# A change to a kernel

A Trainium2 kernel in raw Bass. Each change is traced through the code before it is run; then its result is given, and at the end why.

## The inputs

From the reference program:

~~~python
kernel_name = 'mk_gps_d1_gnn_r8_b4d0e2'
~~~

The reference program's inputs, by name, type and shape:

~~~text
x: float32 [1250, 1024]
src: int32 [20000]
dst: int32 [20000]
L0_gnn_W_self0: float32 [1024, 1024]
L0_gnn_W_neigh0: float32 [1024, 1024]
L0_gnn_b0: float32 [1024]
L0_gnn_W_self1: float32 [1024, 1024]
L0_gnn_W_neigh1: float32 [1024, 1024]
L0_gnn_b1: float32 [1024]
L0_mix_w_qkv: float32 [1024, 3072]
L0_mix_w_out: float32 [1024, 1024]
L0_mix_b_out: float32 [1024]
L0_mix_proj: float32 [16, 64, 256]
L0_ffn_w1: float32 [512, 1024]
L0_ffn_conv_w: float32 [512, 1, 3]
L0_ffn_conv_b: float32 [512]
L0_ffn_w2: float32 [1024, 512]
~~~

## The kernel

This version passes the check below. Parts that the changes do not touch are left out, as marked.

~~~python
from contextlib import ExitStack
import concourse.bass as bass
from concourse import mybir
F32 = mybir.dt.float32
F32R = mybir.dt.float32r
BF16 = mybir.dt.bfloat16
I32 = mybir.dt.int32
ALU = mybir.AluOpType
ACT = mybir.ActivationFunctionType
AX_X = mybir.AxisListType.X
ds = bass.ds
N, D, E = 1250, 1024, 20000
P = 128
M = 125
NT = N // M
M_EVEN = 112
KC = D // P
CT = 3
CW = 418
WIDTH = (CW, CW, N - 2 * CW)
BANK = 512
EPS_LN = 1e-5
W = 25
NW = N // W
GROUPS = ((0, 15), (15, 35), (35, NW))
WC = NT * W
EC = 4
# ... lines 28 to 34 left out
PW = 256
HID = 512
HC = HID // P
EPS_Q = 1e-5
PAIRS = NT // 2
# ... lines 40 to 60 left out
class Pool:
    def __init__(self, nc, stack, tag):
        self.nc, self.stack, self.tag, self.sems = nc, stack, tag, []
# ... lines 64 to 68 left out
    def psum(self, name, shape, dt=F32):
        return self.stack.enter_context(self.nc.psum_tensor(f"{self.tag}_{name}", shape, dt))
    def bank(self, name):
        return self.psum(name, [P, BANK])
    def sem(self, name):
        self.sems.append(self.nc.alloc_semaphore(name=f"{self.tag}_{name}"))
        return self.sems[-1]
# ... lines 76 to 81 left out
def spread_dma(engine, to, what, sem):
    engine.dma_start(to[0:M_EVEN], what[0:M_EVEN]).then_inc(sem, 16)
    engine.dma_start(to[M_EVEN:M], what[M_EVEN:M]).then_inc(sem, 16)
# ... lines 85 to 88 left out
def cols(t, off=0):
    return slice(t * CW + off, t * CW + off + WIDTH[t])
def exact_product(pe, out, pairs):
    for n, (lh, ll, rh, rl) in enumerate(pairs):
        first, final = n == 0, n == len(pairs) - 1
        pe.matmul(out, lh, rh, start=first, stop=False)
        pe.matmul(out, lh, rl, start=False, stop=False)
        last = pe.matmul(out, ll, rh, start=False, stop=final)
    return last
def stage_nodes(nc, space, x, edges_dram, w_v, w_next, ident, ident_b, ones_r, xT_hi, xT_lo, adj, x_all, wide, v_dram):
# ... lines 99 to 101 left out
    with ExitStack() as stack:
# ... lines 103 to 126 left out
        edges = space.sb("edges", [P, 2, NW, EC], I32)
# ... lines 128 to 139 left out
        bank = [m.bank(f"bank{i}") for i in range(4)]
# ... lines 141 to 163 left out
        v_out = [m.sem(f"v_out{i}") for i in range(2)]
# ... lines 165 to 549 left out
        def _(pe):
# ... lines 551 to 600 left out
            nc.tensor.matmul(ps_sum[:, 0:NW + 4], ones_r[0:M, :].bitcast(F32), part[0:M, :],
# ... lines 602 to 610 left out
            with pe.If(every > 0):
                pe.wait_ge(window_kept, NW)
                pe.sem_inc(all_kept, 2)
                with pe.Fori(0, NW // 2) as q:
                    for i in range(2):
# ... lines 616 to 619 left out
                            group(i, base + g * (2 * GC), False, False)
                        group(i, base + (ER - 2 * GC), False, True)
                        pe.wait_ge(all_hot_used, base + (ER + 2 * GC))
                        pe.sem_inc(all_done, 1)
        return m, m.hand_over([*v_out, v_last_out])
def stage_sage0(nc, space, before, w_neigh, w_self, bias, ffn_w1T, ffn_w2T, xT_hi, xT_lo, adj, adj_dram, wide, inv_col,
                ident, ones_r, unit_w, hT_hi_dram, hT_lo_dram, w1T_dram, w2T_dram, w_next):
    with ExitStack() as stack:
        m = Pool(nc, stack, "sage0")
        wide_hi, wide_lo, wide_raw = wide
        wn_hi, wn_lo, wn_raw = (t[:, :, PW:2 * PW] for t in wide)
        ws_hi, ws_lo, ws_raw = ([t[:, :, s * P:(s + 1) * P] for s in range(2)] for t in wide)
        p_hi = space.sb("p_hi", [P, NT, PW], F32R)
# ... lines 633 to 642 left out
        raw_f = space.sb("raw_f", [P, D], F32)
        next_hi, next_lo, next_raw = (t[:, :, PW:PW + P] for t in wide)
        tern = space.sb("tern", [P, D], BF16)
        totals = space.sb("totals", [P, 2, 4], F32)
        total = space.sb("total", [P, 2], F32)
        scale = space.sb("scale", [P, 2], F32)
        ps_p = [m.bank(f"ps_p{i}") for i in range(2)]
        ps_s = [m.bank(f"ps_s{t}") for t in range(CT)]
        ps_n = [m.bank(f"ps_n{t}") for t in range(CT)]
        bias_in = m.sem("bias_in")
        adj_out = m.sem("adj_out")
        deg_added = m.sem("deg_added")
        deg_hi_ready = m.sem("deg_hi_ready")
# ... lines 656 to 673 left out
        pre_ready = m.sem("pre_ready")
        h_hi_ready = m.sem("h_hi_ready")
        h_ready = m.sem("h_ready")
# ... lines 677 to 682 stand in the diff
        total_summed = m.sem("total_summed")
        scale_ready = m.sem("scale_ready")
        rounded = m.sem("rounded")
# ... lines 686 to 689 left out
        block = stack.enter_context(nc.Block())
        NF_PAN, NCH = D // P, D // PW
        WS_AFTER = (4, 7)
        PIECES = [(ffn_w1T[2 * i * P:2 * (i + 1) * P, :], w1T_dram[:, 2 * i:2 * i + 2, :], HID, 0) for i in range(4)]
        PIECES += [(ffn_w2T[i * P:(i + 1) * P, :], w2T_dram[:, i:i + 1, :], D, 1) for i in range(4)]
        @block.sync
        def _(sp):
# ... lines 697 to 711 left out
            for f in range(NF_PAN):
# ... lines 713 to 728 left out
                if f == NF_PAN - 2:
                    sp.wait_ge(p_done, NCH * NT)
                    sp.dma_start(next_raw, panel(w_next, 0)).then_inc(next_in, 16)
                for t in range(CT):
                    sp.wait_ge(h_hi_ready, f * CT + t + 1)
                    sp.dma_start(hT_hi_dram[f * P:(f + 1) * P, cols(t)], h_hi[:, t, 0:WIDTH[t]].bitcast(F32)).then_inc(h_out[t], 16)
                    sp.wait_ge(h_ready, f * CT + t + 1)
                    sp.dma_start(hT_lo_dram[f * P:(f + 1) * P, cols(t)], h_lo[:, t, 0:WIDTH[t]].bitcast(F32)).then_inc(h_out[t], 16)
# ... lines 737 to 793 left out
        def _(dve):
# ... lines 795 to 799 left out
            def keep_p(n):
                dve.wait_ge(p_hi_ready, n + 1)
                nc.vector.tensor_tensor(p_lo[0:M, n % NT, :], ps_p[n % 2][0:M, 0:PW], p_hi[0:M, n % NT, :].bitcast(F32),
                                        ALU.subtract).then_inc(p_ready, 1)
            def add_degrees(a):
                if a > 1:
                    dve.wait_ge(deg_added, a - 1)
                nc.vector.tensor_tensor(deg[0:M, :], adj[0:M, 0, :].bitcast(F32) if a == 1 else deg[0:M, :],
                                        adj[0:M, a, :].bitcast(F32), ALU.add).then_inc(deg_added, 1)
# ... lines 809 to 815 left out
            def step():
                dve.wait_ge(total_summed, 1)
                link(nc.vector.tensor_scalar(unit_w[:, :], ps_p[1][:, 300:302], 1.0 / (HID * D), EPS_Q, ALU.mult, ALU.max))
                nc.vector.reciprocal(scale[:, :], unit_w[:, :]).then_inc(scale_ready, 1)
            def before_relu(f, t):
# ... lines 821 to 828 left out
                if f:
                    dve.wait_ge(h_out[t], 32 * f)
                nc.vector.scalar_tensor_tensor(pre[:, t, wide_t], ps_s[t][:, wide_t], b_col[:, f:f + 1],
                                               mean[:, n % 2, wide_t], ALU.add, ALU.add).then_inc(pre_ready, 1)
            def low_part(f, t):
# ... lines 834 to 836 left out
                nc.vector.scalar_tensor_tensor(h_lo[:, t, wide_t], pre[:, t, wide_t], 0.0, h_hi[:, t, wide_t].bitcast(F32),
                                               ALU.max, ALU.subtract).then_inc(h_ready, 1)
            for f in range(NF_PAN):
# ... lines 840 to 846 left out
                if f == 0:
                    dve.wait_ge(deg_hi_ready, 1)
                    nc.vector.tensor_tensor(deg_lo[0:M, :], deg[0:M, :], deg_hi[0:M, :].bitcast(F32),
                                            ALU.subtract).then_inc(deg_lo_ready, 1)
# ... lines 851 to 853 left out
                if f == 0:
                    dve.wait_ge(bias_in, 16)
                    for t in range(CT):
                        dve.wait_ge(deg_ready, t + 1)
                        nc.vector.tensor_scalar(inv_row[:, cols(t)], ps_n[t][:, 0:WIDTH[t]], 1.0, None, ALU.max).then_inc(clamped, 1)
                    for t in range(CT):
                        dve.wait_ge(clamped, t + 1)
                        nc.vector.reciprocal(inv_row[:, cols(t)], inv_row[:, cols(t)]).then_inc(inv_ready, 1)
                    dve.wait_ge(inv_ready, CT)
                if f >= 4:
                    clip(2 * f - 8)
# ... lines 865 to 871 stand in the diff
                else:
                    for t in range(CT):
# ... lines 874 to 878 left out
                if f % 2 == 0 and f // 2 + 1 < NCH:
                    dve.wait_ge(wn_hi_ready, f // 2 + 1)
                    nc.vector.tensor_tensor(wn_lo, wn_raw, wn_hi.bitcast(F32), ALU.subtract).then_inc(wn_ready, 1)
                if f == 0:
                    dve.wait_ge(col_ready, 1)
                    nc.vector.tensor_copy(inv_col[0:M, :], ps_p[0][0:M, 300:300 + NT]).then_inc(col_kept, 1)
        @block.tensor
        def _(pe):
# ... lines 887 to 912 left out
            for f in range(NF_PAN):
# ... lines 914 to 916 left out
                for t in range(CT):
# ... lines 918 to 921 left out
                    exact_product(pe, ps_s[t][:, 0:WIDTH[t]],
                                  [(ws_hi[f % 2][:, k, :], ws_lo[f % 2][:, k, :], xT_hi[:, k, cols(t)], xT_lo[:, k, cols(t)])
                                   for k in range(KC)]).then_inc(s_done, 1)
                if f == 3:
                    pe.wait_ge(total_ready, 1)
                    pe.wait_ge(p_ready, 2 * NT)
                    nc.tensor.matmul(ps_p[1][:, 300:302], ones_r[:, :].bitcast(F32), total[:, :],
# ... lines 929 to 931 left out
                for t in range(CT):
# ... lines 933 to 936 left out
                    for a in range(NT):
                        at = slice(f % 2 * P, (f % 2 + 1) * P)
                        pe.matmul(ps_n[t][:, 0:WIDTH[t]], p_hi[0:M, a, at], adj[0:M, a, cols(t)],
                                  start=(a == 0), stop=False)
                        last = pe.matmul(ps_n[t][:, 0:WIDTH[t]], p_lo[0:M, a, at], adj[0:M, a, cols(t)],
                                         start=False, stop=(a == NT - 1))
# ... lines 943 to 948 stand in the diff
VW = HD + 2
PAIR = 2 * M
STEPS = NT // 2
EPS_Z = 1e-6
FILL = 6
EARLY = 3
ADJ_EARLY = 2
def stage_attention(nc, space, before, w_qkv, proj, xT_hi, xT_lo, ident, v_dram, oT_hi_dram, oT_lo_dram,
                    hT_hi_dram, hT_lo_dram, next_raw, w_next, wn_hi, wn_lo, p_parts, v_out, h_out, k_first, adj,
                    adj_dram):
    with ExitStack() as stack:
        m = Pool(nc, stack, "att")
        raw = {n: space.sb(f"raw_{n}", [P, KC, P], F32) for n in "qk"}
        w_hi = {n: space.sb(f"w{n}_hi", [P, KC, P], F32R) for n in "qk"}
        w_lo = {n: space.sb(f"w{n}_lo", [P, KC, P], F32R) for n in "qk"}
# ... lines 964 to 980 left out
        pj_hi = space.sb("pj_hi", [P, 2 * NF], F32R)
        pj_lo = space.sb("pj_lo", [P, 2 * NF], F32R)
        neg_max = space.sb("neg_max", [P, 2, 2], F32)
        den = space.sb("den", [P, 2, PAIR], F32)
        att = space.sb("att", [P, PAIR], F32)
        ps_g = [m.psum(f"ps_g{i}", [P, BANK]) for i in range(2)]
        ps_z = [m.psum(f"ps_z{i}", [P, BANK]) for i in range(2)]
        ps_t = [m.psum(f"ps_t{i}", [P, BANK]) for i in range(2)]
        ps_kv = m.psum("ps_kv", [P, BANK])
        ps_o = m.psum("ps_o", [P, BANK])
        m.take(v_out)
        m.take(h_out)
        raw_in = {n: m.sem(f"raw_{n}_in") for n in "qkvp"}
        adj_in = [m.sem(f"adj_in{i}") for i in range(ADJ_EARLY)]
# ... lines 995 to 1004 left out
        g_done = {n: m.sem(f"{n}_done") for n in "qk"}
        t_hi_ready = {n: m.sem(f"{n}T_hi_ready") for n in "qk"}
        t_ready = {n: m.sem(f"{n}T_ready") for n in "qk"}
        z_done = m.sem("z_done")
# ... lines 1009 to 1024 left out
        o_kept = m.sem("o_kept")
# ... lines 1026 to 1029 left out
        att_out = m.sem("att_out")
# ... lines 1031 to 1036 left out
        BANKS = {"q": ((0, "k", 0, 2), (1, "k", 0, 3), (0, "q", 0, 1)),
                 "k": ((1, "q", -1, 2), (0, "q", -1, 3), (1, "k", 0, 1))}
        @block.sync
        def _(sp):
            def load_w(n, hp):
                sp.dma_start(raw[n][:, :, :], panel(w_qkv[:, OFF[n] * D:(OFF[n] + 1) * D], hp)).then_inc(raw_in[n], 16)
            def load_p(hp):
                for r in HALVES:
                    sp.dma_start(raw_p[r, :].rearrange("d (h f) -> d h f", h=2),
                                 proj[ds(hp * 2, 2), :, :].rearrange("h d f -> d h f")).then_inc(raw_in["p"], 16)
            def store(hp, s):
                sp.wait_ge(att_split, hp * STEPS + (s + 2))
                sp.dma_start(oT_hi_dram[ds(hp * P, P), s * PAIR:(s + 1) * PAIR], att_hi[:, :].bitcast(F32)).then_inc(att_out, 16)
                sp.dma_start(oT_lo_dram[ds(hp * P, P), s * PAIR:(s + 1) * PAIR], att_lo[:, :].bitcast(F32)).then_inc(att_out, 16)
# ... lines 1051 to 1055 left out
            for i, stores in enumerate((3 * NT // 2, 3 * NT // 2 - 1, 1)):
                sp.wait_ge(v_out[i], 16 * stores)
            load_v(0)
            load_w("k", 1)
            sp.dma_start(next_raw[:, :, :], panel(w_next, 0, PW)).then_inc(next_in, 16)
            for hp in range(HP):
                if hp + 1 < HP:
# ... lines 1063 to 1071 left out
                if hp + 2 < HP:
                    sp.wait_ge(w_ready["k"], hp + 2)
                    load_w("k", hp + 2)
                if hp == HP - 1:
                    for c in range(CT):
                        sp.wait_ge(h_out[c], 32 * KC)
                    for c in range(CT):
                        sp.wait_ge(g_done["q"], hp * CT + (c + 1))
                        for part, dram in ((xT_hi, hT_hi_dram), (xT_lo, hT_lo_dram)):
# ... lines 1081 to 1086 stand in the diff
                sp.wait_ge(h_in[c], 32)
        @block.gpsimd
        def _(pool):
# ... lines 1090 to 1092 left out
            def split_att(hp, s):
                n = hp * STEPS + s
# ... lines 1095 to 1099 left out
                pool.wait_ge(att_out, 32 * (n + 1))
                nc.gpsimd.tensor_copy(att_hi[:, :], att[:, :]).then_inc(att_hi_ready, 1)
                pool.wait_ge(att_hi_ready, n + 1)
                nc.gpsimd.tensor_tensor(att_lo[:, :], att[:, :], att_hi[:, :].bitcast(F32),
                                        ALU.subtract).then_inc(att_split, 1)
            def split_v(hp):
# ... lines 1106 to 1109 left out
                nc.gpsimd.tensor_tensor(v_lo[0:M, :, :, 0:HD], raw_v[0:M, :, :, :], v_hi[0:M, :, :, 0:HD].bitcast(F32),
                                        ALU.subtract).then_inc(v_ready, 1)
            def split_k(hp, t):
                if t % 2 == 0:
# ... lines 1114 to 1116 left out
                    pool.wait_ge(k_even_ready, hp * STEPS + (t // 2 + 1))
                else:
                    pool.wait_ge(k_odd_ready, hp * STEPS + (t // 2 + 1))
                nc.gpsimd.tensor_tensor(k_lo[0:M, t % 2, :], feat[0:M, t % 2, :], k_hi[0:M, t % 2, :].bitcast(F32),
                                        ALU.subtract).then_inc(k_ready, 1)
            pool.sem_inc(k_ready, 2)
            pool.sem_inc(att_split, 1)
            pool.sem_inc(att_out, 32)
# ... lines 1125 to 1127 left out
            pool.wait_ge(g_done["k"], CT)
            split_w("k", 1)
            for hp in range(HP):
                for s in range(STEPS):
# ... lines 1132 to 1135 left out
                if hp + 1 < HP:
                    pool.wait_ge(g_done["q"], hp * CT + CT)
                    split_w("q", hp + 1)
                    split_v(hp + 1)
                if hp == HP - 1:
                    pool.wait_ge(next_in, 16)
                    for n in "qk":
                        pool.wait_ge(w_ready[n], HP)
                    nc.gpsimd.tensor_copy(wn_hi[:, :, :], next_raw[:, :, :]).then_inc(wn_hi_ready, 1)
                for s in (0, 1):
                    split_att(hp, s)
                if hp + 2 < HP:
                    pool.wait_ge(g_done["k"], hp * CT + 2 * CT)
# ... lines 1149 to 1158 stand in the diff
                act.wait_ge(g_done[n], hp * CT + (t + 1))
                for h, r in enumerate(HALVES):
                    nc.scalar.copy(headT[n][h][r, cols(t)], ps_g[BANKS[n][t][0]][r, 0:WIDTH[t]]).then_inc(t_hi_ready[n], 1)
# ... lines 1162 to 1202 left out
            def keep_out(hp, s):
# ... lines 1204 to 1210 left out
                nc.scalar.activation(den[HD:P, n % 2, :], ps_o[0:HD, PAIR:2 * PAIR], ACT.Copy,
                                     bias=EPS_Z).then_inc(o_kept, 1)
# ... lines 1213 to 1368 left out
        def _(pe):
            def gemm(n, hp, first, count, start_up=False):
                hi, lo = k_first if start_up else (w_hi[n], w_lo[n])
                for u in range(first, first + count):
                    t, k = divmod(u, KC)
                    bank, whose, ahead, c = BANKS[n][t]
                    if u == 0:
                        pe.wait_ge(w_ready[n], hp + 1)
                    if k == 0 and not (start_up and whose == "q"):
                        pe.wait_ge(t_ready[whose], hp * (2 * CT) + 2 * (ahead * CT + c))
                    out = ps_g[bank][:, 0:WIDTH[t]]
                    pe.matmul(out, hi[:, k, :], xT_hi[:, k, cols(t)], start=(k == 0), stop=False)
                    pe.matmul(out, hi[:, k, :], xT_lo[:, k, cols(t)], start=False, stop=False)
                    last = pe.matmul(out, lo[:, k, :], xT_hi[:, k, cols(t)], start=False, stop=(k == KC - 1))
                    if k == KC - 1:
                        last.then_inc(g_done[n], 1)
# ... lines 1385 to 1419 left out
            def multiply(hp, s):
# ... lines 1421 to 1424 left out
                if hp or s:
                    pe.wait_ge(o_kept, hp * STEPS + s)
# ... lines 1427 to 1437 left out
            def fill(t, first, end):
                if first == 0:
                    if t == 0:
                        pe.wait_ge(wn_ready, 1)
                        pe.wait_ge(t_ready["q"], HP * 2 * CT)
                    pe.wait_ge(h_in[((t + 1) * M - 1) // CW], 32)
                    if t >= 2:
                        pe.wait_ge(p_ready, t - 1)
                out = ps_g[t % 2][0:M, 0:PW]
                for k in range(first, end):
                    pe.matmul(out, xT_hi[:, k, tile(t)], wn_hi[:, k, :], start=(k == 0), stop=False)
                    pe.matmul(out, xT_hi[:, k, tile(t)], wn_lo[:, k, :], start=False, stop=False)
                    last = pe.matmul(out, xT_lo[:, k, tile(t)], wn_hi[:, k, :], start=False, stop=(k == KC - 1))
                if end == KC:
                    last.then_inc(p_done, 1)
            def pair(hp, last=False):
# ... lines 1454 to 1472 left out
                for s in range(STEPS):
# ... lines 1474 to 1480 left out
                    else:
                        turn_q(hp, 2 * s - 2)
# ... lines 1483 to 1489 stand in the diff
                    if s >= 2:
                        multiply(hp, s - 2)
# ... lines 1492 to 1511 stand in the diff
                adj_dram, att_out, adj_in, p_parts, oT_hi_dram, oT_lo_dram, out_parts, out_raw, o_first):
    with ExitStack() as stack:
        m = Pool(nc, stack, "sage1")
        mean = space.sb("mean", [P, 2, PW], F32)
        mid = space.sb("mid", [P, 2, PW], F32)
        bias2 = space.over("bias2", "mean", [P, D], F32)
        bias = space.sb("bias", [P, D], F32)
        x_in = space.sb("x_in", [P, 2, PW], F32)
        ps_p = [m.bank(f"ps_p{i}") for i in range(2)]
        ps_a = [m.bank(f"ps_a{i}") for i in range(2)]
        ps_s = [m.bank(f"ps_s{i}") for i in range(2)]
        m.take([att_out])
        m.take(adj_in)
        adj_in = adj_in + [m.sem(f"adj_in{i}") for i in range(ADJ_EARLY, PAIRS)]
# ... lines 1526 to 1535 left out
        mid_out = [m.sem(f"mid_out{i}") for i in range(2)]
# ... lines 1537 to 1543 left out
        out_ready = m.sem("out_ready")
        o_in = m.sem("o_in")
        block = stack.enter_context(nc.Block())
# ... lines 1547 to 1553 left out
        def _(sp):
            def load_w(n, j):
                sp.dma_start(raw[n][:, :, :], panel(w_neigh if n == "n" else w_self, j, PW)).then_inc(raw_in[n], 16)
            def load_o(t):
                for i, dram in enumerate((oT_hi_dram, oT_lo_dram)):
                    sp.dma_start(o_first[t][:, i, :, :].bitcast(F32), dram[:, tile(t)].rearrange("(c p) n -> p c n", p=P)
                                 ).then_inc(o_in, 16)
            def load_base(t, j):
                sp.dma_start(x_in[0:M, t % 2, :], x[tile(t), ds(j * PW, PW)]).then_inc(base_in[t % 2], 16)
            sp.sem_inc(raw_in["n"], 16)
            load_w("s", 0)
            for v, to in ((b_graph, bias), (b_out, bias2)):
                sp.dma_start(to[:, :], v.rearrange("(a n) -> a n", a=1).to_broadcast([P, D])).then_inc(bias_in, 16)
# ... lines 1567 to 1572 left out
            def step(j, last=False):
                if last:
                    sp.wait_ge(att_out, 32 * HP * STEPS + 32)
                    sp.wait_ge(w_ready["n"], NPAN)
                    sp.dma_start(out_raw[0][:, :, :], panel(w_out, 0, PW)).then_inc(out_in[0], 16)
                    sp.wait_ge(w_ready["s"], NPAN)
                    sp.dma_start(out_raw[1][:, :, :], panel(w_out, 1, PW)).then_inc(out_in[1], 16)
                for t in range(NT):
                    if not last and t == NEXT_AFTER:
                        load_next(j)
                    if last and t == 3:
                        sp.wait_ge(out_hi_ready, 1)
                        sp.wait_ge(out_ready, 1)
# ... lines 1586 to 1648 left out
        def _(dve):
# ... lines 1650 to 1653 left out
            def step(j, first=0, last=False):
                for t in range(first, NT):
                    dve.wait_ge(p_hi_ready, j * NT + (t + 1))
                    nc.vector.tensor_tensor(p_lo[t], ps_p[t % 2][0:M, 0:PW], p_hi[t].bitcast(F32),
                                            ALU.subtract).then_inc(p_ready, 1)
                    if t == S_AFTER:
                        split_w("s", j)
                for t in range(NT):
# ... lines 1662 to 1674 left out
                    dve.wait_ge(mid_out[t % 2], j * (16 * NT // 2) + 16 * (t // 2 + 1))
                    nc.vector.tensor_tensor(mid[0:M, t % 2, :], ps_s[t % 2][0:M, 0:PW], mean[0:M, t % 2, :],
                                            ALU.add).then_inc(mid_ready, 1)
                    if last and t in SPLIT_AFTER:
                        i = SPLIT_AFTER.index(t)
                        dve.wait_ge(out_hi_ready, i + 1)
                        nc.vector.tensor_tensor(out_parts[:, i, 1, :, :], out_raw[i][:, :, :],
                                                out_parts[:, i, 0, :, :].bitcast(F32), ALU.subtract).then_inc(out_ready, 1)
            dve.sem_inc(p_ready, 2 + FILL)
            dve.sem_inc(mid_ready, 2)
            for i in range(2):
                dve.sem_inc(mid_out[i], 16)
            dve.sem_inc(w_ready["n"], 1)
# ... lines 1688 to 1692 left out
        def _(pe):
            def dense(out, n, t):
                return exact_product(pe, out, [(hT_hi[:, k, tile(t)], hT_lo[:, k, tile(t)], w_hi[n][:, k, :],
                                                w_lo[n][:, k, :]) for k in range(KC)])
            def step(j, first=0):
                pe.wait_ge(w_ready["n"], j + 1)
                for t in range(first, NT):
                    pe.wait_ge(p_ready, j * NT + (t + 1))
                    dense(ps_p[t % 2][0:M, 0:PW], "n", t).then_inc(p_done, 1)
                pe.wait_ge(w_ready["s"], j + 1)
                for t in range(NT):
# ... lines 1704 to 1707 left out
                    if t % 2 == 0:
                        pe.wait_ge(adj_in[t // 2], 32)
                    for a in range(NT):
                        pe.matmul(ps_a[t % 2][0:M, 0:PW], adj[0:M, t // 2, a, of(t)], p_hi[a],
                                  start=(a == 0), stop=False)
                        last = pe.matmul(ps_a[t % 2][0:M, 0:PW], adj[0:M, t // 2, a, of(t)], p_lo[a],
                                         start=False, stop=(a == NT - 1))
                    last.then_inc(agg_done, 1)
            pe.sem_inc(p_done, FILL)
# ... lines 1717 to 1722 stand in the diff
LAST_T = NT - 1
def whose(u):
    return next(g for g, (a, b) in enumerate(GROUPS_T) if a <= min(u + 1, LAST_T) < b)
def stage_tail(nc, codes, between, rest, before, w_out, mid_dram, oT_hi_dram, oT_lo_dram, conv_w, conv_b, w1T_dram, w2T_dram, out,
               ident, ident_b, unit_w, w_parts, out_raw2, o, mid_out):
    with ExitStack() as stack:
        m = Pool(nc, stack, "tail")
        stack.callback(m.close)
        x1 = codes.sb("x1", [P, NT, D], F32)
        w1T = codes.sb("w1T", [P, KC, HID], BF16)
        w2T = codes.sb("w2T", [P, HC, D], BF16)
# ... lines 1734 to 1736 left out
        code = rest.sb("code", [P, 2, D], BF16)
        y = rest.sb("y", [P, D], F32)
# ... lines 1739 to 1743 left out
        res = rest.sb("res", [P, 2, BANK], F32)
        cw = rest.sb("cw", [P, HC, 3], F32)
        cb = rest.sb("cb", [P, HC], F32)
        stats = rest.sb("stats", [P, 2, 2, 6], F32)
        norm_x = rest.sb("norm_x", [P, NT, 8], F32)
        step_x = rest.sb("step_x", [P, NT], F32)
        unit = rest.sb("unit", [P, NT, 4], F32)
        spare = rest.sb("spare", [P, 2], F32)
        ps_x = [m.bank(f"ps_x{i}") for i in range(2)]
        ps_h = [m.bank(f"ps_h{i}") for i in range(2)]
        ps_s = m.bank("ps_s")
        ps_t = m.psum("ps_t", [P, 2 * BANK], BF16)
        ps_o = [m.bank(f"ps_o{i}") for i in range(2)]
        m.take(mid_out)
# ... lines 1758 to 1760 left out
        o_in = [m.sem(f"o_in{b}") for b in range(2)]
# ... lines 1762 to 1764 left out
        x_done = m.sem("x_done")
# ... lines 1766 to 1772 left out
        kept = m.sem("kept")
# ... lines 1774 to 1808 left out
        def _(sp):
            def load_o(t):
                for i, dram in enumerate((oT_hi_dram, oT_lo_dram)):
                    sp.dma_start(o[t % 2][:, i, :, :].bitcast(F32), dram[:, tile(t)].rearrange("(c p) n -> p c n", p=P)
                                 ).then_inc(o_in[t % 2], 16)
            def load_mid(t):
                spread_dma(sp, x1[:, t, :], mid_dram[tile(t), :], m_in[t])
            for i in range(2):
                sp.wait_ge(mid_out[i], 16 * (D // PW * NT // 2 + 1))
# ... lines 1818 to 1850 left out
        def _(pe):
            def product(t, i):
                n = place[t, i]
                if i == 0 and t >= 2:
                    pe.wait_ge(o_in[t % 2], 32 * (t // 2))
                if i == 1 and t == 0:
                    pe.wait_ge(w_ready, 2)
                if n >= 2:
                    pe.wait_ge(x_added, n - 1)
                exact_product(pe, ps_x[n % 2][0:M, :].rearrange("p (a n) -> p a n", n=PW),
                              [(o[t % 2][:, 0, k, :], o[t % 2][:, 1, k, :], w_parts[i][:, :, 0, k, :], w_parts[i][:, :, 1, k, :])
                               for k in range(KC)]).then_inc(x_done, 1)
            def turn(t, codes_turned):
                pe.wait_ge(code_ready, t + 1)
                if t:
                    pe.wait_ge(kept, t)
# ... lines 1867 to 1880 left out
            def first_dense(g):
# ... lines 1882 to 1884 left out
                pe.wait_ge(kept, b)
# ... lines 1886 to 1894 left out
            def turn_s(u):
# ... lines 1896 to 1900 left out
                for c in range(HC):
                    last = pe.transpose(bank_s(u)[0:M, c * P:(c + 1) * P], h[:, c, tile(u)], ident[:, :])
                last.then_inc(s_turned, 1)
            def turn_code(u, behind):
                pe.wait_ge(code2_ready, u + 1)
                pe.wait_ge(kept, behind + 1)
                if u:
                    pe.wait_ge(c_kept, u)
                for c in range(HC):
                    last = pe.transpose(ps_t[:, c * P:c * P + M], code2[0:M, u % 2, c * P:(c + 1) * P], ident_b[0:M, 0:M])
                last.then_inc(c_turned, 1)
            def second_dense(u):
                pe.wait_ge(c_kept, u + 1)
                for i in range(2):
                    if u == LAST_T:
                        pe.wait_ge((half_ready, res_ready)[i], (1, LAST_T)[i])
                    elif u:
# ... lines 1918 to 1921 left out
                    last.then_inc(o_done, 1)
            def idle_products(count, g):
# ... lines 1924 to 1930 stand in the diff
            product(2, 0)
            turn(0, 0)
            product(2, 1)
            turn(1, 0)
            spread_steps(0)
            for t in range(3, NT):
                product(t, 0)
                if t % 2:
                    g = (t - 3) // 2
                    first_dense(g)
                    product(t, 1)
# ... lines 1942 to 1946 left out
                else:
# ... lines 1948 to 1952 left out
                    product(t, 1)
# ... lines 1954 to 1976 left out
        def _(act):
            def split_w(i, raw):
                nc.scalar.copy(w_parts[1][:, i - 2, 0, :, :], raw).then_inc(w_hi_ready, 1)
# ... lines 1980 to 2102 left out
        def _(dve):
# ... lines 2104 to 2242 left out
            codes2(8)
            first_half(7)
            codes2(9)
            both_halves(8)
            both_halves(9)
def program(nc, x, edges, W_self0, W_neigh0, b0, W_self1, W_neigh1, b1, w_qkv, w_out, b_out, proj,
            ffn_w1T, ffn_conv_w, ffn_conv_b, ffn_w2T, out):
    def dram(name, shape, dt=F32):
        return nc.dram_tensor(name, shape, dt, kind="Internal").ap()
    adj_dram, v_dram = dram("adj_dram", (M, NT, N)), dram("v", (N, D))
    hT_hi, hT_lo = dram("hT_hi", (D, N)), dram("hT_lo", (D, N))
    oT_hi, oT_lo = dram("oT_hi", (D, N)), dram("oT_lo", (D, N))
    mid = dram("mid", (N, D))
    w1T_dram, w2T_dram = dram("w1T", (P, KC, HID), BF16), dram("w2T", (P, HC, D), BF16)
    small = Space(nc, "all", SBUF_FIRST)
    ident = small.sb("ident", [P, P], F32)
    ident_b = small.sb("ident_b", [P, P], BF16)
    ones_r = small.sb("ones_r", [P, P], F32R)
    unit_w = small.sb("unit_w", [P, 2], F32)
    inv_col = small.sb("inv_col", [P, NT], F32)
    turned = Space(nc, "turned", small.at)
    xT_hi = turned.sb("hi", [P, KC, N], F32R)
    xT_lo = turned.sb("lo", [P, KC, N], F32R)
    graph = Space(nc, "graph", turned.at)
    adj = graph.sb("adj", [P, NT, N], F32R)
    x_all = graph.over("x_all", "adj", [P, NT, D], F32)
    wide = (graph.sb("wide_hi", [P, KC, 2 * PW], F32R), graph.sb("wide_lo", [P, KC, 2 * PW], F32R),
            graph.over("wide_raw", "wide_lo", [P, KC, 2 * PW], F32))
    nodes, v_out = stage_nodes(nc, Space(nc, "nodes", graph.at), x, edges, w_qkv[:, 2 * D:3 * D], W_neigh0, ident, ident_b, ones_r,
                xT_hi, xT_lo, adj, x_all, wide, v_dram)
    sage0, h_out, k_first = stage_sage0(
        nc, Space(nc, "sage0", graph.at), nodes, W_neigh0, W_self0, b0, ffn_w1T, ffn_w2T, xT_hi, xT_lo, adj, adj_dram,
        wide, inv_col, ident, ones_r, unit_w, hT_hi, hT_lo, w1T_dram, w2T_dram, w_qkv[:, D:2 * D])
    later = Space(nc, "later", turned.at)
    next_raw = later.sb("next_raw", [P, KC, PW], F32)
    late = Space(nc, "late", later.at)
    w1_hi, w1_lo = {"n": late.sb("wn_hi", [P, KC, PW], F32R)}, {"n": late.sb("wn_lo", [P, KC, PW], F32R)}
    adj1 = late.sb("adj", [P, PAIRS, NT, 2 * M], F32R)
    p_at = SBUF_END - 8 * NT * PW
    p_all = nc.alloc_sbuf_tensor_at("late_p", [P, NT, 2, PW], F32R, offset=p_at)
    p_parts = [(p_all[0:M, NT - 1 - t, 0, :], p_all[0:M, NT - 1 - t, 1, :]) for t in range(NT)]
    att = Space(nc, "att", later.at)
    attention, att_out, adj_in = stage_attention(nc, att, sage0, w_qkv, proj, xT_hi, xT_lo, ident, v_dram, oT_hi, oT_lo,
                    hT_hi, hT_lo, next_raw, W_neigh1, w1_hi["n"], w1_lo["n"], p_parts, v_out, h_out, k_first, adj1, adj_dram)
    assert graph.place["wide_hi"] >= att.place["att_lo"] and att.place["kT_1"] >= graph.place["wide_lo"] + 4 * (KC * 2 * PW - P)
    assert att.place["wq_lo"] == late.place["adj"] and att.at <= p_at + 8 * PW * (NT - FILL)
    w1_raw = {"n": next_raw, "s": late.sb("raw_s", [P, KC, PW], F32)}
    w1_hi["s"], w1_lo["s"] = late.sb("ws_hi", [P, KC, PW], F32R), late.sb("ws_lo", [P, KC, PW], F32R)
    panel_size = 4 * PW * KC
    freed = Space(nc, "freed", late.place["wn_hi"])
    out_parts = [freed.sb("out_first", [P, 2, 2, KC, PW], F32R)]
    out_raw2 = freed.sb("out_raw2", [P, KC, PW], F32)
    o_kept = [freed.sb("o_even", [P, 2, KC, M], F32R), later.over("o_odd", "next_raw", [P, 2, KC, M], F32R)]
    between = Space(nc, "tail1", freed.at)
    out_parts.append(nc.alloc_sbuf_tensor_at("late_out_second", [P, 2, 2, KC, PW], F32R, offset=late.at - 4 * panel_size))
    assert freed.place["out_raw2"] >= late.place["adj"] + 8000 * 2 and freed.place["o_even"] <= late.place["adj"] + 10000 * 3
    sage1, mid_out = stage_sage1(nc, Space(nc, "sage1", late.at), attention, W_neigh1, W_self1, b1, b_out, x, w_out, xT_hi, xT_lo, inv_col, mid,
                w1_raw, w1_hi, w1_lo, adj1, adj_dram, att_out, adj_in, p_parts, oT_hi, oT_lo, out_parts[0], (next_raw, w1_raw["s"], out_raw2), o_kept)
    codes, rest = Space(nc, "tail0", small.at), Space(nc, "tail2", late.at)
    stage_tail(nc, codes, between, rest, sage1, w_out, mid, oT_hi, oT_lo, ffn_conv_w, ffn_conv_b, w1T_dram, w2T_dram, out,
               ident, ident_b, unit_w, out_parts, out_raw2, o_kept, mid_out)
    assert between.at <= late.at - 4 * panel_size
INPUTS = ["x", "L0_gnn_W_self0", "L0_gnn_W_neigh0", "L0_gnn_b0", "L0_gnn_W_self1", "L0_gnn_W_neigh1",
          "L0_gnn_b1", "L0_mix_w_qkv", "L0_mix_w_out", "L0_mix_b_out", "L0_mix_proj", "L0_ffn_w1", "L0_ffn_conv_w",
          "L0_ffn_conv_b", "L0_ffn_w2"]
def kernel(**inputs):
# ... lines 2309 to 2313 left out
    for name in INPUTS:
        turn = name in ("L0_ffn_w1", "L0_ffn_w2")
        arrays[f"in_{name}"] = np.ascontiguousarray(np.transpose(inputs[name]) if turn else inputs[name])
        if name == "x":
            lists = np.stack([np.asarray(inputs["dst"]), np.asarray(inputs["src"])])
            arrays["in_edges"] = np.ascontiguousarray(np.pad(lists, ((0, 0), (0, ECAP)), constant_values=-1))
    args = [nc.dram_tensor(name, a.shape, mybir.dt.from_np(a.dtype), kind="ExternalInput").ap()
            for name, a in arrays.items()]
    out = nc.dram_tensor("out", (N, D), F32, kind="ExternalOutput").ap()
    program(nc, *args, out)
    run = run_bass_kernel_spmd(nc, [arrays], core_ids=[0])
    return run.results[0]["out"]
~~~

## The check

Each version is built for the chip and then run in the instruction-level simulator with its race detector on. The run must end, and the outputs must be finite and agree with the reference within bounds. A version can fail by a data race, a semaphore race, a deadlock, NaN or inf, wrong values, a read of memory that it has not written, or a refusal by the build. The simulator fills memory that was never written with NaN and refuses most reads of bytes that still belong to an earlier tile.

## Change 1, to the kernel above

~~~diff
--- before.py
+++ after.py
@@ -677,6 +677,7 @@
         h_out = [m.sem(f"h_out{t}") for t in range(CT)]
         next_in = m.sem("next_in")
         next_hi_ready = m.sem("next_hi_ready")
+        next_ready = m.sem("next_ready")
         f_in = m.sem("f_in")
         f_seen = m.sem("f_seen")
         total_ready = m.sem("total_ready")
@@ -865,7 +866,7 @@
                     clip(2 * f - 7)
                 if f == NF_PAN - 1:
                     dve.wait_ge(next_hi_ready, 1)
-                    nc.vector.tensor_tensor(next_lo, next_raw, next_hi.bitcast(F32), ALU.subtract)
+                    nc.vector.tensor_tensor(next_lo, next_raw, next_hi.bitcast(F32), ALU.subtract).then_inc(next_ready, 1)
                     for t in range(CT):
                         before_relu(f, t)
                         low_part(f, t)
@@ -943,6 +944,12 @@
                     last.then_inc(agg_done, 1)
                 if f == 0:
                     turn_degrees()
+            pe.wait_ge(next_ready, 1)
+            for k in range(KC):
+                out = ps_p[1][:, 0:WIDTH[0]]
+                pe.matmul(out, next_hi[:, k, :], xT_hi[:, k, cols(0)], start=(k == 0), stop=False)
+                pe.matmul(out, next_hi[:, k, :], xT_lo[:, k, cols(0)], start=False, stop=False)
+                pe.matmul(out, next_lo[:, k, :], xT_hi[:, k, cols(0)], start=False, stop=(k == KC - 1))
         return m, m.hand_over(h_out), (next_hi, next_lo)
 HEADS, HD, NF = 16, 64, 256
 HP = HEADS // 2
@@ -1081,6 +1088,9 @@
                             sp.dma_start(part[:, :, cols(c)].bitcast(F32), panel(dram[:, cols(c)], 0, WIDTH[c])).then_inc(h_in[c], 16)
                 for s in (0, 1):
                     store(hp, s)
+            sp.wait_ge(z_done, HP * 2 * NT)
+            for i in range(ADJ_EARLY):
+                spread_dma(sp, adj[:, i, :, :].bitcast(F32), adj_dram[:, :, 2 * i * M:2 * (i + 1) * M], adj_in[i])
             for s in (2, 3, 4):
                 store(HP - 1, s)
             for c in range(CT):
@@ -1149,10 +1159,6 @@
                     split_w("k", hp + 2)
             for s in (2, 3, 4):
                 split_att(HP - 1, s)
-            pool.wait_ge(z_done, HP * 2 * NT)
-            pool.wait_ge(g_done["q"], HP * CT)
-            for i in range(ADJ_EARLY):
-                spread_dma(pool, adj[:, i, :, :].bitcast(F32), adj_dram[:, :, 2 * i * M:2 * (i + 1) * M], adj_in[i])
         @block.scalar
         def _(act):
             def keep(n, hp, t):
@@ -1483,7 +1489,7 @@
                         turn_q(hp, 2 * s - 1)
                         if not last:
                             some("k", hp + 1, s, True)
-                        elif s >= STEPS - EARLY:
+                        elif s > STEPS - EARLY:
                             fill(s - (STEPS - EARLY), 0, KC // 2)
                     if s == 1:
                         turn_kv(hp)
@@ -1492,20 +1498,25 @@
                     if not last:
                         some("k", hp + 1, s, False)
                     elif s >= STEPS - EARLY:
+                        if s == STEPS - EARLY:
+                            fill(0, 0, KC // 2)
                         fill(s - (STEPS - EARLY), KC // 2, KC)
             pe.sem_inc(feat_ready, 2)
             pe.sem_inc(kv_added, 2)
             pe.sem_inc(q_turned, 2)
             pe.sem_inc(out_done, 1)
             pe.sem_inc(w_ready["k"], 1)
-            gemm("k", 0, 0, CT * KC, start_up=True)
+            pe.sem_inc(g_done["k"], 1)
+            gemm("k", 0, KC, (CT - 1) * KC, start_up=True)
             for hp in range(HP):
                 pair(hp, last=hp == HP - 1)
             turn_q(HP - 1, NT - 2)
             turn_q(HP - 1, NT - 1)
+            fill(EARLY, 0, KC // 2)
             multiply(HP - 1, 3)
+            fill(EARLY, KC // 2, KC)
             multiply(HP - 1, 4)
-            for t in range(EARLY, FILL):
+            for t in range(EARLY + 1, FILL):
                 fill(t, 0, KC)
         return m, m.hand_over([att_out])[0], m.hand_over(adj_in)
 def stage_sage1(nc, space, before, w_neigh, w_self, b_graph, b_out, x, w_out, hT_hi, hT_lo, inv_col, mid_dram, raw, w_hi, w_lo, adj,
@@ -1717,6 +1728,11 @@
             step(0, first=FILL)
             with pe.Fori(1, NPAN) as j:
                 step(j)
+            pe.wait_ge(out_ready, 2)
+            pe.wait_ge(o_in, 64)
+            exact_product(pe, ps_p[0][0:M, :].rearrange("p (a n) -> p a n", n=PW),
+                          [(o_first[0][:, 0, k, :], o_first[0][:, 1, k, :], out_parts[:, :, 0, k, :], out_parts[:, :, 1, k, :])
+                           for k in range(KC)])
         return m, m.hand_over(mid_out)
 GROUPS_T = tuple((t, t + 2) for t in range(0, NT, 2))
 NG = len(GROUPS_T)
@@ -1924,7 +1940,7 @@
                 pe.wait_ge(h_ready, HC * g)
                 for _ in range(count):
                     pe.matmul(ps_h[0][:, :], ident_b[:, :], w2T[:, 0, 0:BANK], start=True, stop=True)
-            product(0, 0)
+            pe.sem_inc(x_done, 1)
             product(1, 0)
             product(0, 1)
             product(1, 1)
~~~

### Trace

1. The hunks in order.
 - `next_ready`: a new semaphore in sage0.
 - DVE's `next_lo` subtract now increments it.
 - At the end of sage0, PE computes the first tile of attention's `k` product into `ps_p[1]`.
 - The two early `adj` loads move from the gpsimd queue to sync, ahead of stores 2, 3 and 4. They keep `z_done` and drop the explicit `g_done["q"]`.
 - The first half of `fill(0)` moves after that step's multiply.
 - PE increments `g_done["k"]` by hand, `gemm` starts at u = KC, and `fill(3)` goes around `multiply(HP - 1, 3)`.
 - Sage1's PE computes one output product into `ps_p[0]`.
 - The tail replaces `product(0, 0)` by `pe.sem_inc(x_done, 1)`.

2. Operands of the sage0 product. `next_hi` and `next_lo` are views `t[:, :, PW:PW + P]` of `wide`, and `k_first` hands these same handles to attention. With KC = 8, the loop issues 24 matmuls over `cols(0)`, width 418, which fits a 512-column bank. k = 0 starts the group and k = 7 stops it. The removed `gemm` trip t = 0 ran the same three matmuls per k, in the same order. `wait_ge(next_ready, 1)` follows the DVE write of `next_lo`, which itself waited on `next_hi_ready`, so both halves are written.

3. Is bank `ps_p[1]` still being read? `keep_p` on DVE reads it, and so does the printed `step()` at columns 300:302. The PE panel loop waits on `p_ready` at f = 3. The p products are all complete by f = 6, since sync waits `p_done` 40 before loading `next_raw`. Each `keep_p` waits on `p_hi_ready`, so the other reader has gone first. The exact DVE call sites of `keep_p` and `step` are left out. The DVE clips from f = 4 need the scale that `step` makes, and the `next_lo` subtract comes at f = 7. The new wait therefore follows those reads in the printed order.

4. Does attention read the right bank? Sage0 enters `ps_p0`, `ps_p1`, three `ps_s` and three `ps_n`: eight banks, opened after the previous stage's stack closed. Attention enters `ps_g0`, `ps_g1` first. `BANKS["k"][0]` is `(1, "q", -1, 2)`, so t = 0 is read from `ps_g[1]`, the second bank in both stages. The bytes were written under `ps_p[1]` and are read under `ps_g[1]`. The tensor is a fixed bank address in raw Bass, and nothing printed rewrites or clears it between. Whether ownership is tracked by name for a raw PSUM tensor is not shown, and the Trainium skill does not say. The physical contents persist, as its PSUM page states for data and bits. This remains the main residual risk.

5. Can the hand increment of `g_done["k"]` fire before that data lands? The PSUM page warns that a sequencer increment is not a completion signal for a preceding matmul. Here the matmuls sit in sage0's own Block and the increment in attention's. Previously `next_lo` carried no increment and was read by attention's PE, so the passing code already relied on the Block boundary to complete another engine's write. That boundary also covers these matmuls.

6. Counts in attention. `g_done["k"]` becomes 1 by hand. u = 8..15 is t = 1 in bank 0 and gives 2; u = 16..23 is t = 2 in bank 1 and gives 3. t = 2 waits `t_ready["k"]` for 2 * (0 + 1) = 2, produced after ACT copies t = 0, which needs `g_done["k"]` of 1. There is no cycle. u = 0 is skipped and with it the `w_ready["k"]` wait, harmless because start-up uses `k_first`. All increments are PE's, in order.

7. Moved `adj` loads. The destination starts at `wq_lo`. One pair takes 10 * 250 * 4 = 10000 bytes, so two reach 20000: `wq_lo`, `wk_lo` and 11808 bytes of tiles whose declarations are left out. Is the dropped `g_done["q"]` wait a loss? Sync's hp = 7 branch waits `hp * CT + (c + 1)`, last 7 * 3 + 3 = 24 = HP * CT. It is already met on that queue. `z_done` = 160 is kept. Gpsimd's program order after `split_att` 2..4 is lost; the left-out tiles decide whether anything relied on it, and no printed line shows one that does. Each load still brings two increments of 16, against `adj_in` waits of 32. The copies are plain and fp32-sized, legal on sync.

8. Could sync stall the store chain? Sync has issued stores 0 and 1 before the new wait. `split_att` for s = 2 needs store 1, which is out. PE's last loop trip calls at most `multiply(7, 2)`, which waits `o_kept` 37, the output of s = 1. Neither needs store 2. Store 2 gates `split_att` 3, after the z products of the final trip by the printed loop shape. The `h_in` loads that `fill` waits for are issued earlier on sync too. No cycle appears.

9. Fill order. s = 2 runs `fill(0)` whole; s = 3 and 4 run `fill(1)` and `fill(2)` in halves; after the pair come `fill(3)` around `multiply(3)`, then 4 and 5. That is six fills, matching FILL, each incrementing `p_done` once in index order. `fill(3)` waits `p_ready` 2, tile 1's copy, whose product ended at s = 3. The ACT and DVE positions of that copy are left out. `fill(2)` already needed tile 0's copy at s = 4, so copies are interleaved there. `fill(3)` uses `ps_g[1]`, `multiply` another bank, so the split accumulation group is not disturbed.

10. Sage1's product. `out_ready` 2 is reached after both `SPLIT_AFTER` panels, and `o_in` 64 means both tiles' two loads of 32. `o_first[0]` and `out_parts` are the handles the tail takes as `o[0]` and `w_parts[0]`, with equal indices. `ps_p[0]` was last read by ACT and DVE for t = 8; DVE's `out_ready` increments come after its `p_lo` loop in that step, and `p_lo` follows `p_hi`. The bank is free.

11. Tail. `ps_x[0]` is the first bank there, as `ps_p[0]` is in sage1. `product(0, 0)` had no wait and one `x_done` increment; the hand increment gives the same 1, and `product(1, 0)` continues to 2. This assumes `place[0, 0]` = 0, as the order of the calls suggests.

12. Weighing. No printed line yields a race, a cycle or a wrong count. The riskiest new access is ACT's read of `ps_g[1]` (and the tail's read of `ps_x[0]`) holding a product from an earlier stage. It is closed by equal bank positions and the Block boundary. Less certain are the hidden tiles under the early `adj` and the hidden copy order for `fill(3)`. The forecast is a pass, with a refused cross-name PSUM read as the nearest alternative.

Verdict before the run: it passes the check (chance of passing: 69 in 100).

### Result

The version read memory that it had not written, or went out of bounds.

~~~text
RuntimeError: Attempt to read data for psum tensor att_ps_g1 (id: 18) accessed memory that's potentially conflicting with
  - sage0_ps_p1 (line 70, 
~~~

## Why change 1 failed

Another version passed the same check. Against the failing version (the hunks that bear on the fault; 7 others are left out):

~~~diff
--- before.py
+++ after.py
@@ -646,7 +646,7 @@
         totals = space.sb("totals", [P, 2, 4], F32)
         total = space.sb("total", [P, 2], F32)
         scale = space.sb("scale", [P, 2], F32)
-        ps_p = [m.bank(f"ps_p{i}") for i in range(2)]
+        ps_p = kept_banks
         ps_s = [m.bank(f"ps_s{t}") for t in range(CT)]
         ps_n = [m.bank(f"ps_n{t}") for t in range(CT)]
         bias_in = m.sem("bias_in")
@@ -990,7 +990,7 @@
         neg_max = space.sb("neg_max", [P, 2, 2], F32)
         den = space.sb("den", [P, 2, PAIR], F32)
         att = space.sb("att", [P, PAIR], F32)
-        ps_g = [m.psum(f"ps_g{i}", [P, BANK]) for i in range(2)]
+        ps_g = kept_banks
         ps_z = [m.psum(f"ps_z{i}", [P, BANK]) for i in range(2)]
         ps_t = [m.psum(f"ps_t{i}", [P, BANK]) for i in range(2)]
         ps_kv = m.psum("ps_kv", [P, BANK])
@@ -1528,7 +1528,7 @@
         bias2 = space.over("bias2", "mean", [P, D], F32)
         bias = space.sb("bias", [P, D], F32)
         x_in = space.sb("x_in", [P, 2, PW], F32)
-        ps_p = [m.bank(f"ps_p{i}") for i in range(2)]
+        ps_p = kept_banks
         ps_a = [m.bank(f"ps_a{i}") for i in range(2)]
         ps_s = [m.bank(f"ps_s{i}") for i in range(2)]
         m.take([att_out])
@@ -1765,7 +1765,7 @@
         step_x = rest.sb("step_x", [P, NT], F32)
         unit = rest.sb("unit", [P, NT, 4], F32)
         spare = rest.sb("spare", [P, 2], F32)
-        ps_x = [m.bank(f"ps_x{i}") for i in range(2)]
+        ps_x = kept_banks
         ps_h = [m.bank(f"ps_h{i}") for i in range(2)]
         ps_s = m.bank("ps_s")
         ps_t = m.psum("ps_t", [P, 2 * BANK], BF16)
@@ -2286,9 +2286,10 @@
             graph.over("wide_raw", "wide_lo", [P, KC, 2 * PW], F32))
     nodes, v_out = stage_nodes(nc, Space(nc, "nodes", graph.at), x, edges, w_qkv[:, 2 * D:3 * D], W_neigh0, ident, ident_b, ones_r,
                 xT_hi, xT_lo, adj, x_all, wide, v_dram)
+    kept_banks = [stack.enter_context(nc.psum_tensor(f"kept{i}", [P, BANK], F32)) for i in range(2)]
     sage0, h_out, k_first = stage_sage0(
         nc, Space(nc, "sage0", graph.at), nodes, W_neigh0, W_self0, b0, ffn_w1T, ffn_w2T, xT_hi, xT_lo, adj, adj_dram,
-        wide, inv_col, ident, ones_r, unit_w, hT_hi, hT_lo, w1T_dram, w2T_dram, w_qkv[:, D:2 * D])
+        wide, inv_col, ident, ones_r, unit_w, hT_hi, hT_lo, w1T_dram, w2T_dram, w_qkv[:, D:2 * D], kept_banks)
     later = Space(nc, "later", turned.at)
     next_raw = later.sb("next_raw", [P, KC, PW], F32)
     late = Space(nc, "late", later.at)
@@ -2336,6 +2337,7 @@
     args = [nc.dram_tensor(name, a.shape, mybir.dt.from_np(a.dtype), kind="ExternalInput").ap()
             for name, a in arrays.items()]
     out = nc.dram_tensor("out", (N, D), F32, kind="ExternalOutput").ap()
-    program(nc, *args, out)
+    with ExitStack() as stack:
+        program(nc, stack, *args, out)
     run = run_bass_kernel_spmd(nc, [arrays], core_ids=[0])
     return run.results[0]["out"]
~~~

The message names the pair: a read of `att_ps_g1` touched memory that may conflict with `sage0_ps_p1`. Change 1 writes the first `k` tile through `out = ps_p[1][:, 0:WIDTH[0]]` in sage0. Attention then skips that tile (`gemm("k", 0, KC, ...)`) and raises `g_done["k"]` by hand. The reading instruction is likely ACT's `nc.scalar.copy(headT[n][h]...` from `ps_g[1]`, since `BANKS["k"][0]` is `(1, "q", -1, 2)`.

Each stage opens its PSUM tensors on its own `ExitStack`, so `att_ps_g1` is a new tensor, not written before this read. The stated check decides: it refuses most reads of bytes that still belong to an earlier tile. In the kernel before the change, attention's PE wrote tile t = 0 under `ps_g` itself.

The repair allocates `kept0` and `kept1` once, on a stack around `program`, and sets `ps_p`, `ps_g` and `ps_x` to `kept_banks`. Writer and reader now share one tensor with one lifetime. That cures the fault, because the bytes are now read through the same tensor that they were written under.

On a chip the failing version would likely read the right values: the message shows the two tensors overlap, and the Trainium skill's PSUM page says nothing resets data within a process. Only the checker objects there; not run.

The trace in hindsight. Step 4 reached the exact place but left it open, as "the main residual risk", where the check's text settles it. It states "The tensor is a fixed bank address in raw Bass" and that ownership by name "is not shown". The check's own text shows it: the simulator "refuses most reads of bytes that still belong to an earlier tile". With `self.stack.enter_context(self.nc.psum_tensor(...))` and a separate `with ExitStack() as stack` in each stage, `sage0_ps_p1` and `att_ps_g1` are visibly two tensors. Physical persistence answered a question about the chip, not about the checker.

Step 11 made the same assumption for sage1's `ps_p[0]` read as the tail's `ps_x[0]`. That is a second instance of the fault, behind the first and not run alone; the passing version shares `kept_banks` there too. Step 12 then called the risk closed by "equal bank positions", which is the faulty premise, though it named the refused read as the nearest alternative.

Step 10's "two loads of 32" is also loose: each of the two tiles has two loads of 16, giving 64.

To carry over. When a change leaves a PSUM result for a later stage to read, check that both stages use the same tensor object and that its allocation stays open across both; an equal bank address under a new name does not satisfy this checker.
